# A change to a kernel

A Trainium2 kernel in raw Bass. Each change is traced through the code before it is run; then its result is given, and at the end why.

## The inputs

The reference program's inputs, by name, type and shape:

~~~text
x: float32 [8, 1024, 128]
adj: int32 [8, 1024, 1024]
L0_gnn_W: float32 [256, 128]
L0_gnn_b: float32 [128]
L0_ffn_hl_w: float32 [4, 32, 128]
L0_ffn_hl_b: float32 [4, 32]
L0_ffn_wq: float32 [4, 4, 32, 32]
L0_ffn_wk: float32 [4, 32, 32]
L0_ffn_wv: float32 [4, 32, 32]
L0_ffn_gate_w: float32 [4, 4, 128]
L0_ffn_gate_b: float32 [4, 4]
L0_ffn_ln_g: float32 [32]
L0_ffn_ln_b: float32 [32]
L0_ffn_fc1_w: float32 [32, 32]
L0_ffn_fc1_b: float32 [32]
L0_ffn_fc2_w: float32 [32, 32]
L0_ffn_fc2_b: float32 [32]
L0_ffn_fnorm_g: float32 [32]
L0_ffn_fnorm_b: float32 [32]
L0_ffn_fgate_w: float32 [4, 128]
~~~

## The kernel

This version passes the check below. Parts that the changes do not touch are left out, as marked.

~~~python
import concourse.bass as bass
from concourse import mybir
from contextlib import ExitStack
def build(nc, x, adj, gnn_w, gnn_b, hl_t, hl_brow, hl_bcol, wq_t, wk_t, wv_t, gate_t, gate_b,
          ln_g, ln_b, fc1_t, fc1_b, fc2_t, fc2_b, fn_g, fn_b, fgate_t, out):
    F32, F32R, BF16 = mybir.dt.float32, mybir.dt.float32r, mybir.dt.bfloat16
    U32, I32 = mybir.dt.uint32, mybir.dt.int32
    ALU = mybir.AluOpType
    ACT = mybir.ActivationFunctionType
    AX = mybir.AxisListType
    B, N, C = x.shape
    P = 128
    T = N // P
    NH, NE, D = 4, 4, 32
    TOP = 25
    ROUNDS = -(-(TOP + 1) // 8)
    TN = N + 8
    NEG = -1.0e30
    SCALE = float(D) ** 0.5
    EPS1, EPS2 = 1e-5, 1e-8
    TILES = B * T
    IDX = 16
    NP = 8
    SPLIT = [[(0, 4), (4, 8)] for b in range(B)]
    BLOCKS = [(b, lo, hi) for b in range(B) for lo, hi in SPLIT[b]]
    NB = len(BLOCKS)
    JOBS = [(f, n) for f in range(NB) for n in range(NH)]
    NJ = len(JOBS)
    first_block = {b: min(f for f in range(NB) if BLOCKS[f][0] == b) for b in range(B)}
    last_block = {b: max(f for f in range(NB) if BLOCKS[f][0] == b) for b in range(B)}
    width = lambda f: P * (BLOCKS[f][2] - BLOCKS[f][1])
    def max_units(f):
        units = []
        for i in range(BLOCKS[f][1], BLOCKS[f][2]):
            cols = P * (i + 1)
            seg = next(s for s in (128, 256, 512, 1024) if cols <= s)
            k = min(NE, 1024 // seg)
            units += [(i, e, k, cols, seg) for e in range(0, NE, k)]
        return units
    MAXU = [(j, *u) for j in range(NJ) for u in max_units(JOBS[j][0])]
    max_from = {}
    for u, (j, *_) in enumerate(MAXU):
        max_from.setdefault(j, u)
    max_from[NJ] = len(MAXU)
    GROUPS, EXPU, group_from, unit_from = [], [], {}, {}
    for j, (f, n) in enumerate(JOBS):
        b, lo, hi = BLOCKS[f]
        group_from[j] = len(GROUPS)
# ... lines 49 to 57 left out
    group_from[NJ], unit_from[len(GROUPS)] = len(GROUPS), len(EXPU)
    unit_end = lambda j: unit_from[group_from[j + 1]]
    TIMES = []
    def at(tau, *stage):
        TIMES.append((tau, len(TIMES), stage))
    GATHER, GATHER0 = 31.3, 25.0
    gathered = lambda g: GATHER0 + GATHER * (g + 1)
    COL_US = 0.00316
    RANK = 2 * ROUNDS + 2
    AGG = 5
# ... lines 68 to 77 left out
        t0 = gathered(T * b - 1) - (25 if b else 20)
# ... lines 79 to 81 left out
    start, end, ready = {}, {}, {}
    for f, (b, lo, hi) in enumerate(BLOCKS):
        a = gathered(T * b + hi - 1) + 7
        for d, name in ((-12, "row_load"), (-6, "xn_t"), (-5, "xn_c"), (0.3, "agg_t"), (1, "agg_c"), (2, "gnn"),
                        (3, "x2"), (4, "x2_store"), (4, "stat"), (5.5, "rstd"), (6.5, "nm"),
                        (7, "norm"), (8.5, "xn2_t"), (9.5, "xn2_c"), (10.5, "sx"), (11.5, "sx_c"),
                        (13, "sx_lo"), (13.5, "sx_store"), (13, "v"), (14, "v_c")):
            at(a + d, name, f)
        ready[f] = a + 14
        for n in range(NH):
            j = NH * f + n
            q = max(ready[f] + 2 * n, start.get(j - 2, 0) + 2)
            for d, name in ((0, "q"), (0.7, "q_hi"), (1.4, "q_lo"), (2, "q_store"), (5, "qk_load")):
# ... lines 95 to 100 left out
            for u in range(len(units)):
                at(start[j] - 5 - room * (len(units) - u) / len(units), "max", max_from[j] + u)
# ... lines 103 to 107 left out
            for g in range(group_from[j], group_from[j + 1]):
# ... lines 109 to 112 left out
                at(t + 3.3, "den", g)
            end[j] = t
            for d, name in ((4, "out_o"), (4, "out_d"), (5.5, "lg"), (6.5, "gate1"), (8, "gate_ex"),
                            (9, "gate2"), (10.3, "gr_t"), (11, "gr_c"), (12, "gt"), (13, "og"),
                            (14.2, "mix"), (15, "mix_c")):
                at(t + d, name, j)
        at(end[NH * f + NH - 1] + 16, "mix_store", f)
    TAIL = (("t_load", -4), ("t_yc", 0), ("t_a1", 0.8), ("t_v1", 2.5), ("t_a2", 3.2), ("t_d1", 5),
            ("t_a3", 6), ("t_h1", 7.5), ("t_a4", 8.3), ("t_d2", 9.3), ("t_h2", 10.5), ("t_a5", 11.3),
            ("t_d3", 12.3), ("t_zc", 13.5), ("t_a6", 14.3), ("t_v2", 16), ("t_a7", 16.8),
            ("t_d4", 18.5), ("t_a8", 19.5), ("t_lg", 21), ("t_d5", 22), ("t_a9", 23), ("t_d6", 24),
            ("t_rw", 25), ("t_d7", 26.5), ("t_store", 28))
    RES_BLOCKS = [f for f in range(NB) if BLOCKS[f][0] < NH]
    t0 = 0
    for f in range(NB):
        need_res = [r for r in RES_BLOCKS if BLOCKS[r][1] < BLOCKS[f][2] and BLOCKS[f][1] < BLOCKS[r][2]]
        t0 = max(t0 + 32, end[NH * f + NH - 1] + 22, max(ready[r] for r in need_res) + 10)
        for name, d in TAIL:
            at(t0 + d, name, f)
    ORDER = [stage for _, _, stage in sorted(TIMES)]
    G_KINDS = ("xn_t", "agg_t", "gnn", "xn2_t", "sx", "v", "q", "row_t", "lg", "gr_t", "gt", "mix",
               "t_yc", "t_v1", "t_h1", "t_h2", "t_zc", "t_v2", "t_lg", "t_rw")
    G_USES = [s for s in ORDER if s[0] in G_KINDS]
    G_AT = {s: k for k, s in enumerate(G_USES)}
# ... lines 137 to 139 left out
    table = [nc.dram_tensor(f"table{b}", (TN, C), F32, kind="Internal").ap() for b in range(B)]
    table_v = [table[b][0:N, :].rearrange("(t p) c -> p t c", p=P) for b in range(B)]
    x2_d = rows(nc.dram_tensor("x2_rows", (B, N, C), F32, kind="Internal").ap())
    mix_d = nc.dram_tensor("mixed_cols", (NB, P, 512), F32, kind="Internal").ap()
    sx_d = nc.dram_tensor("sx_cols", (2, 3, P, 512), F32, kind="Internal").ap()
    q_d = nc.dram_tensor("q_cols", (2, 2, P, 512), F32, kind="Internal").ap()
    ctx = ExitStack()
    with ctx:
        sb = lambda name, shape, dt=F32: ctx.enter_context(nc.sbuf_tensor(name, shape, dt))
        sem = lambda name: ctx.enter_context(nc.semaphore(name))
        ident = sb("ident", [P, P])
        identb = sb("identb", [P, P], BF16)
        mask_qk = sb("mask_qk", [P, P], BF16)
        mask_kq = sb("mask_kq", [P, P], BF16)
        ones_row = sb("ones_row", [1, P])
        ones_den = sb("ones_den", [P, D])
        head_avg = sb("head_avg", [P, P])
        centre = sb("centre", [P, P])
        pick = sb("pick", [P, NE])
# ... lines 159 to 167 left out
        w_in = sb("w_in", [D, 8, NE, D])
        w_turned = sb("w_turned", [P, 2, NH * D])
        w_m = sb("w_m", [P, NE * D])
        w_v = sb("w_v", [P, NH * D])
        w_gate = sb("w_gate", [P, NH, NE])
        b_gate = sb("b_gate", [P, NH, NE])
        LG = NE * NE + NE
        w_gx = sb("w_gx", [P, NH, LG])
        w_dx = sb("w_dx", [P, NH, LG])
# ... lines 177 to 182 left out
        rstd, nmr = sb("rstd", [P, T]), sb("nmr", [P, T])
        xn = sb("xn", [P, T, C])
        adj_t = [sb(f"adj_t{i}", [P, N], I32) for i in range(2)]
        score = sb("score", [P, N])
# ... lines 187 to 192 left out
        agg_t, xn_t = sb("agg_t", [P, 512]), sb("xn_t", [P, 512])
        x2 = [sb(f"x2_{i}", [P, 4, C]) for i in range(2)]
# ... lines 195 to 197 left out
        xn2_t = sb("xn2_t", [P, 512])
        sx = [sb(f"sx{i}", [P, 512]) for i in range(2)]
        sx_hl = sb("sx_hl", [P, 2, 512], F32R)
        resid = sb("resid", [P, N])
        k_st = sb("k_st", [97, NH, N], F32R)
        v_sb = [sb(f"v_sb{i}", [P, T, NH * D]) for i in range(2)]
        q_hl = sb("q_hl", [P, 2, 512], F32R)
        q_st = [sb(f"q_st{i}", [97, NE, 512], F32R) for i in range(3)]
        rep = [sb(f"rep{i}", [P, 512]) for i in range(2)]
        mx = [sb(f"mx{i}", [P, NE, 4]) for i in range(2)]
        mrow = sb("mrow", [NE * 4, P], F32R)
        probs = [sb(f"probs{i}", [P, 512]) for i in range(NP)]
        o_t, den_t, og = sb("o_t", [P, 512]), sb("den_t", [P, 512]), sb("og", [P, 512])
        rden, lg_s, lg_e, gs, gr = (sb(k, [P, 4, NE]) for k in ("rden", "lg_s", "lg_e", "gs", "gr"))
        part_lg, lg = sb("part_lg", [P, 4, NE, NE]), sb("lg", [P, 4, NE])
        g4 = sb("g4", [P, 3, 4])
        gr_t = sb("gr_t", [NE * 4, P])
# ... lines 215 to 219 left out
        MX = ctx.enter_context(nc.psum_tensor("MX", [P, 1024], F32))
        ST = [ctx.enter_context(nc.psum_tensor(f"ST{i}", [P, 512], F32)) for i in range(2)]
        PVO = ctx.enter_context(nc.psum_tensor("PVO", [P, 512], F32))
        PVD = ctx.enter_context(nc.psum_tensor("PVD", [P, 512], F32))
        G = [ctx.enter_context(nc.psum_tensor(f"G{i}", [P, 512], F32)) for i in range(2)]
        gbank = lambda *stage: G[G_AT[stage] % 2]
        consts, masks, w_loaded, zeroed = sem("consts"), sem("masks"), sem("w_loaded"), sem("zeroed")
# ... lines 227 to 234 left out
        xnt_pe, xnt_act, aggt_pe, aggt_act = sem("xnt_pe"), sem("xnt_act"), sem("aggt_pe"), sem("aggt_act")
        gnn_pe, x2_dve, x2_stored = sem("gnn_pe"), sem("x2_dve"), sem("x2_stored")
# ... lines 237 to 245 left out
        mx_pe, mx_dve = sem("mx_pe"), sem("mx_dve")
        row_pe, row_act, row_in = sem("row_pe"), sem("row_act"), sem("row_in")
        st_pe, exp_act, pv_pe = sem("st_pe"), sem("exp_act"), sem("pv_pe")
        ot_dve, den_act = sem("ot_dve"), sem("den_act")
        lg_pe, gate_dve, gate_act = sem("lg_pe"), sem("gate_dve"), sem("gate_act")
# ... lines 251 to 254 left out
        T_PE = ["t_yc", "t_v1", "t_h1", "t_h2", "t_zc", "t_v2", "t_lg", "t_rw"]
        T_ACT = ["yc", "sq", "l1", "s1", "fx", "r1", "r2", "zc", "sz", "l2", "s2", "fo", "ex"]
        T_DVE = ["yn", "z1", "z2", "zn", "lm", "ls", "su", "re", "gs", "om", "out"]
        GATE = ["rd", "pl", "sl", "max", "sub", "sum", "rec", "gs", "gr"]
# ... lines 259 to 261 left out
        gate_at = lambda j, k: len(GATE) * j + GATE.index(k) + 1
        RANKED = 2 * ROUNDS
        N_LOADS = 3 + 1 + 4 + 3 * 4 + 4 + 4 * 6
        def g_freed(stage):
            kind, k = stage
            return {
                "xn_t": (xnt_act, k + 1), "agg_t": (aggt_act, k + 1), "gnn": (x2_dve, k + 1),
                "xn2_t": (xn2t_act, k + 1), "sx": (sx_act, 2 * (k + 1)), "v": (v_act, k + 1),
                "q": (q_dve, k + 1), "row_t": (row_act, k + 1), "lg": (gate_dve, gate_at(k, "pl")),
                "gr_t": (grt_act, k + 1), "gt": (og_dve, k + 1), "mix": (mix_act, k + 1),
                "t_yc": (tail_act, t_act(k, "sq")), "t_v1": (tail_act, t_act(k, "l1")),
                "t_h1": (tail_act, t_act(k, "r1")), "t_h2": (tail_act, t_act(k, "r2")),
                "t_zc": (tail_act, t_act(k, "sz")), "t_v2": (tail_act, t_act(k, "l2")),
                "t_lg": (tail_dve, t_dve(k, "ls")), "t_rw": (tail_dve, t_dve(k, "om")),
            }[kind]
        block = ctx.enter_context(nc.Block())
        def wait(e, s, value):
            if value > 0:
                e.wait_ge(s, value)
        @block.sync
        def _(sp):
            def setup():
                load = lambda dst, src: sp.dma_start(dst, src).then_inc(w_loaded, 16)
                load(w_gnn[:, :, :], gnn_w.rearrange("(a p) o -> p a o", p=P))
                load(w_hl[:, :], hl_t)
                load(b_hl[:, :], hl_brow.rearrange("a (p c) -> (a p) c", c=1))
                load(w_in[:, 0:4, :, :], wq_t.rearrange("d (n e) o -> d n e o", e=NE))
                for e in range(NE):
                    load(w_in[:, 4:8, e, :], wk_t)
                sp.wait_ge(consts, 1)
                for n in range(NH):
                    q = slice(D * n, D * n + D)
                    load(w_v[q, q], wv_t[:, n, :])
                    load(w_fc1[q, q], fc1_t)
                    load(w_fc2[q, q], fc2_t)
                load(w_gate[:, :, :], gate_t)
                load(b_gate[:, :, :], gate_b.partition_broadcast(P))
                load(w_fg[:, :], fgate_t)
                load(b_gnn[:, :], gnn_b)
                for name, src in (("ln_g", ln_g), ("ln_b", ln_b), ("fc1_b", fc1_b),
                                  ("fc2_b", fc2_b), ("fn_g", fn_g), ("fn_b", fn_b)):
                    for r in range(4):
                        load(cols[name][D * r:D * r + D, :], src)
# ... lines 305 to 402 left out
        def _(pool):
# ... lines 404 to 416 left out
            pool.memset(ones_den[:, :], 1.0)
            pool.memset(pick[:, :], 0.0)
# ... lines 419 to 422 left out
            for m in (ident, identb):
                pool.affine_select(out=m[:, :], in_=m[:, :], compare_op=ALU.not_equal, fill=1.0,
                                   base=0, pattern=[[-1, P]], channel_multiplier=1).then_inc(masks, 1)
            pool.affine_select(out=pick[:, :], in_=pick[:, :], compare_op=ALU.not_equal, fill=1.0,
                               base=0, pattern=[[-D, NE]], channel_multiplier=1).then_inc(masks, 1)
            pool.affine_select(out=mask_qk[:, :], in_=mask_qk[:, :], compare_op=ALU.is_ge, fill=NEG,
                               base=0, pattern=[[-1, P]], channel_multiplier=1).then_inc(masks, 1)
            pool.affine_select(out=mask_kq[:, :], in_=mask_kq[:, :], compare_op=ALU.is_ge, fill=NEG,
                               base=0, pattern=[[1, P]], channel_multiplier=-1).then_inc(masks, 1)
            pool.affine_select(out=spread[:, :, :].rearrange("p t (e d) -> p t e d", d=D),
                               in_=spread[:, :, :].rearrange("p t (e d) -> p t e d", d=D),
                               compare_op=ALU.not_equal, fill=1.0, base=0,
                               pattern=[[-4, 4], [-1, NE], [0, D]], channel_multiplier=1).then_inc(masks, 1)
            pool.wait_ge(masks, 7)
            for r in range(4):
                q = slice(D * r, D * r + D)
                pool.memset(head_avg[q, q], 1.0 / D).then_inc(masks, 1)
            pool.wait_ge(masks, 11)
            pool.memset(k_st[96:97, :, :].bitcast(F32), 1.0).then_inc(masks, 1)
            pool.wait_ge(masks, 12)
# ... lines 443 to 454 left out
        def _(act):
            act.preload_act_table_set("natural_log_exp_and_others")
            act.wait_ge(consts, 1)
            def setup():
                act.wait_ge(w_turn_pe, 1)
                act.activation(w_turned[:, :, :].rearrange("p a c -> p (a c)"), MX[:, 0:2 * P], ACT.Copy)\
                   .then_inc(w_turn_act, 1)
                act.wait_ge(w_turn_pe, 2)
                for e, ps in enumerate((*ST, PVO, PVD)):
                    last = act.activation(w_m[:, D * e:D * e + D], ps[:, 0:D], ACT.Copy)
                last.then_inc(w_turn_act, 1)
                act.wait_ge(w_loaded, 16 * N_LOADS)
            for kind, k, *more in ORDER:
# ... lines 468 to 535 left out
                elif kind == "row_c":
                    m = NE * width(JOBS[k][0]) // P
                    act.wait_ge(row_pe, k + 1)
                    wait(act, row_in, 16 * k)
                    act.activation(mrow[0:m, :], gbank("row_t", k)[0:m, 0:P], ACT.Copy, scale=-1.0)\
                       .then_inc(row_act, 1)
                elif kind == "score":
                    g, e, ne, w = EXPU[k]
                    act.wait_ge(st_pe, k + 1)
                    if k >= NP:
                        act.wait_ge(pv_pe, EXPU[k - NP][0] + 1)
                    act.activation(probs[k % NP][:, 0:ne * w], ST[k % 2][:, 0:ne * w], ACT.Exp, scale=SCALE)\
                       .then_inc(exp_act, 1)
                elif kind == "out_d":
                    w = width(JOBS[k][0])
                    act.wait_ge(pv_pe, group_from[k + 1])
                    wait(act, lg_pe, k)
                    act.activation(den_t[:, 0:w], PVD[:, 0:w], ACT.Copy).then_inc(den_act, 1)
                elif kind == "gate_ex":
                    nt = width(JOBS[k][0]) // P
                    act.wait_ge(gate_dve, gate_at(k, "sub"))
                    act.activation(lg_e[:, 0:nt, :], lg_s[:, 0:nt, :], ACT.Exp).then_inc(gate_act, 1)
                elif kind == "gr_c":
# ... lines 559 to 603 left out
        def _(pe):
            mm = pe.matmul
            def opened(*stage):
                k = G_AT[stage]
                if k >= 2:
                    pe.wait_ge(*g_freed(G_USES[k - 2]))
                return G[k % 2]
            def turn(ps, src, tiles):
                for t in range(tiles):
                    m = pe.transpose(ps[:, t * P:(t + 1) * P], src[:, t, :], ident[:, :])
                return m
            pe.wait_ge(w_loaded, 16 * N_LOADS)
            pe.wait_ge(masks, 12)
            pe.wait_ge(w_ready, 1)
            for n in range(NH):
                pe.transpose(MX[:, n * D:(n + 1) * D], w_in[:, n, :, :].rearrange("p e o -> p (e o)"),
                             ident[0:D, 0:D])
                m = pe.transpose(MX[:, P + n * D:P + (n + 1) * D],
# ... lines 622 to 624 left out
            for n in range(NH):
                for e, ps in enumerate((*ST, PVO, PVD)):
                    q = slice(D * e, D * e + D)
                    m = mm(ps[D * n:D * n + D, 0:D], w_turned[q, 0, n * D:(n + 1) * D],
# ... lines 629 to 631 left out
            for kind, k, *more in ORDER:
# ... lines 633 to 673 left out
                elif kind == "max":
# ... lines 675 to 679 left out
                    wait(pe, mx_dve, k)
                    for e in range(e0, e0 + ne):
                        base = seg * (e - e0)
                        for c in range(0, n_cols, 512):
                            w = min(512, n_cols - c)
                            diag = c + w == n_cols
                            m = mm(MX[:, base + c:base + c + w], q_st[j % 3][0:96, e, t * P:(t + 1) * P],
                                   k_st[0:96, n, c:c + w], start=True, stop=not diag)
                        m = mm(MX[:, base + n_cols - P:base + n_cols], identb[:, :], mask_qk[:, :],
                               start=False, stop=True)
                    m.then_inc(mx_pe, 1)
                elif kind == "row_t":
                    m = NE * width(JOBS[k][0]) // P
                    ps = opened("row_t", k)
                    pe.wait_ge(mx_dve, max_from[k + 1])
                    pe.transpose(ps[0:m, 0:P], mx[k % 2][:, :, 0:m // NE], ident[:, :])\
                      .then_inc(row_pe, 1)
                elif kind == "score":
# ... lines 698 to 702 left out
                    wait(pe, exp_act, k - 1)
                    for e in range(e0, e0 + ne):
                        c = w * (e - e0)
                        m = mm(ST[k % 2][:, c:c + w], k_st[0:97, n, kt * P:(kt + 1) * P],
                               q_st[j % 3][0:97, e, off:off + w], start=True, stop=not diag)
                        if diag:
                            m = mm(ST[k % 2][:, c:c + P], identb[:, :], mask_kq[:, :], start=False, stop=True)
                    m.then_inc(st_pe, 1)
                elif kind == "pv":
# ... lines 712 to 717 left out
                    for u in range(unit_from[k], unit_from[k + 1]):
                        for i in range(EXPU[u][2]):
                            e = EXPU[u][1] + i
                            mm(PVO[D * e:D * e + D, off:off + w], v_sb[BLOCKS[f][0] % 2][:, kt, n * D:(n + 1) * D],
                               probs[u % NP][:, w * i:w * (i + 1)], start=kt == 0, stop=ends)
                elif kind == "den":
                    j, kt, off, w, _, ends = GROUPS[k]
                    if kt == 0:
                        wait(pe, den_act, j)
                    for u in range(unit_from[k], unit_from[k + 1]):
                        for i in range(EXPU[u][2]):
                            e = EXPU[u][1] + i
                            m = mm(PVD[D * e:D * e + D, off:off + w], ones_den[:, :],
                                   probs[u % NP][:, w * i:w * (i + 1)], start=kt == 0, stop=ends)
                    m.then_inc(pv_pe, 1)
                elif kind == "lg":
                    f, n = JOBS[k]
                    ps = opened("lg", k)
                    pe.wait_ge(ot_dve, k + 1)
                    pe.wait_ge(den_act, k + 1)
                    for t in range(width(f) // P):
                        c = slice(t * P, (t + 1) * P)
                        mm(ps[:, t * LG:(t + 1) * LG], o_t[:, c], w_gx[:, n, :], start=True, stop=False)
                        m = mm(ps[:, t * LG:(t + 1) * LG], den_t[:, c], w_dx[:, n, :], start=False, stop=True)
                    m.then_inc(lg_pe, 1)
                elif kind == "gr_t":
                    m = NE * width(JOBS[k][0]) // P
# ... lines 745 to 799 left out
        def _(dve):
            dve.wait_ge(masks, 1)
            dve.tensor_copy(prio[:, :], score[:, :].bitcast(I32)).then_inc(rank_dve, 1)
            dve.wait_ge(rank_dve, 1)
            def setup():
                dve.wait_ge(masks, 11)
                dve.wait_ge(w_loaded, 16 * N_LOADS)
                dve.tensor_tensor(centre[:, :], ident[:, :], head_avg[:, :], ALU.subtract)
                for e in range(NE):
                    q = slice(D * e, D * e + D)
                    dve.tensor_copy(stack[q, :], ident[q, q])
                    dve.tensor_copy(w_gx[q, :, 0:16].rearrange("p n (g e) -> p n g e", e=NE)[:, :, :, e], w_gate[q, :, :])
                    dve.tensor_scalar(w_dx[:, :, 0:16].rearrange("p n (g e) -> p n g e", e=NE)[:, :, :, e],
                                      b_gate[:, :, :], pick[:, e:e + 1], 1.0 / NE, ALU.mult, ALU.mult)
                for n in range(NH):
                    last = dve.tensor_copy(w_dx[:, n, 16:20], pick[:, :])
                last.then_inc(w_ready, 1)
            def moments(src, st, m, tiles, s, base):
                for t in range(tiles):
                    last = dve.bn_stats(st[:, t, :], src[:, t, :])
                last.then_inc(s, 1)
                dve.wait_ge(s, base + 1)
                for t in range(tiles):
                    last = dve.bn_aggr(m[:, t, :], st[:, t, :])
                last.then_inc(s, 1)
            def over(small, like):
                return small.unsqueeze(len(small.shape)).broadcast_to(like)
            for kind, k, *more in ORDER:
# ... lines 828 to 904 left out
                elif kind == "max":
# ... lines 906 to 908 left out
                    src = MX[:, 0:ne * seg].rearrange("p (e c) -> p e c", c=seg)[:, :, 0:n_cols]
                    dve.tensor_reduce(mx[j % 2][:, e0:e0 + ne, t], src, AX.X, ALU.max).then_inc(mx_dve, 1)
                elif kind == "out_o":
                    w = width(JOBS[k][0])
                    dve.wait_ge(pv_pe, group_from[k + 1])
                    dve.wait_ge(rep_in[k % 2], 64 * (k // 2 + 1))
                    wait(dve, lg_pe, k)
                    wait(dve, og_dve, k)
                    dve.scalar_tensor_tensor(o_t[:, 0:w], rep[k % 2][:, 0:w], 0.0, PVO[:, 0:w],
                                             ALU.not_equal, ALU.mult).then_inc(ot_dve, 1)
                elif kind == "gate1":
                    nt = width(JOBS[k][0]) // P
                    dve.wait_ge(lg_pe, k + 1)
                    lgs = gbank("lg", k)[:, 0:nt * LG].rearrange("p (t c) -> p t c", c=LG)
                    dve.reciprocal(rden[:, 0:nt, :], lgs[:, :, NE * NE:LG]).then_inc(gate_dve, 1)
                    dve.wait_ge(gate_dve, gate_at(k, "rd"))
                    dve.tensor_tensor(part_lg[:, 0:nt, :, :],
                                      lgs[:, :, 0:NE * NE].rearrange("p t (g e) -> p t g e", e=NE),
                                      rden[:, 0:nt, :].unsqueeze(2).broadcast_to([P, nt, NE, NE]), ALU.mult)\
                       .then_inc(gate_dve, 1)
                    dve.wait_ge(gate_dve, gate_at(k, "pl"))
                    dve.tensor_reduce(lg[:, 0:nt, :], part_lg[:, 0:nt, :, :], AX.X, ALU.add).then_inc(gate_dve, 1)
                    dve.wait_ge(gate_dve, gate_at(k, "sl"))
                    dve.tensor_reduce(g4[:, 0, 0:nt], lg[:, 0:nt, :], AX.X, ALU.max).then_inc(gate_dve, 1)
                    dve.wait_ge(gate_dve, gate_at(k, "max"))
                    dve.tensor_tensor(lg_s[:, 0:nt, :], lg[:, 0:nt, :], over(g4[:, 0, 0:nt], [P, nt, NE]),
                                      ALU.subtract).then_inc(gate_dve, 1)
                elif kind == "gate2":
                    nt = width(JOBS[k][0]) // P
# ... lines 938 to 952 left out
                    dve.tensor_tensor(og[:, 0:w], o_t[:, 0:w], gbank("gt", k)[:, 0:w], ALU.mult).then_inc(og_dve, 1)
# ... lines 954 to 988 left out
                    dve.tensor_tensor(flat, gbank("t_rw", k)[:, 0:w].rearrange("p (g d) -> p g d", d=D),
                                      over(tl[:, 2, 0:nt, :].rearrange("p t n -> p (t n)"), [P, nt * NH, D]),
                                      ALU.mult).then_inc(tail_dve, 1)
                    dve.wait_ge(tail_dve, t_dve(k, "om"))
                    dve.tensor_tensor(to[:, 0:nt, :], to[:, 0:nt, :], tx[:, 0:nt, :], ALU.add).then_inc(tail_dve, 1)
def kernel(x, adj, L0_gnn_W, L0_gnn_b, L0_ffn_hl_w, L0_ffn_hl_b, L0_ffn_wq, L0_ffn_wk, L0_ffn_wv,
# ... lines 995 to 1002 left out
    ne = np.asarray(L0_ffn_wq).shape[1]
# ... lines 1004 to 1018 left out
    args = [nc.dram_tensor(f"in_{k}", v.shape, mybir.dt.from_np(v.dtype), kind="ExternalInput").ap()
            for k, v in ins.items()]
    out = nc.dram_tensor("out", ins["x"].shape, mybir.dt.float32, kind="ExternalOutput").ap()
# ... lines 1022 to 1025 left out
~~~

## The check

Each version is built for the chip and then run in the instruction-level simulator with its race detector on. The run must end, and the outputs must be finite and agree with the reference within bounds. A version can fail by a data race, a semaphore race, a deadlock, NaN or inf, wrong values, a read of memory that it has not written, or a refusal by the build. The simulator fills memory that was never written with NaN and refuses most reads of bytes that still belong to an earlier tile.

## Change 1, to the kernel above

~~~diff
--- before.py
+++ after.py
@@ -99,7 +99,9 @@
             start[j] = max(end.get(j - 1, 0), begin + need + 5)
             room = start[j] - 5 - max(begin, start[j] - 5 - 2.5 * need)
             for u in range(len(units)):
-                at(start[j] - 5 - room * (len(units) - u) / len(units), "max", max_from[j] + u)
+                t = start[j] - 5 - room * (len(units) - u) / len(units)
+                at(t, "max", max_from[j] + u)
+                at(t + 1.6, "total", max_from[j] + u)
             at(start[j] - 4.2, "row_t", j)
             at(start[j] - 3.6, "row_c", j)
             at(start[j] - 3, "row_in", j)
@@ -110,27 +112,27 @@
                     at(t, "score", u)
                     t += COL_US * EXPU[u][2] * EXPU[u][3]
                 at(t + 1.7, "pv", g)
-                at(t + 3.3, "den", g)
             end[j] = t
-            for d, name in ((4, "out_o"), (4, "out_d"), (5.5, "lg"), (6.5, "gate1"), (8, "gate_ex"),
-                            (9, "gate2"), (10.3, "gr_t"), (11, "gr_c"), (12, "gt"), (13, "og"),
-                            (14.2, "mix"), (15, "mix_c")):
+            for d, name in ((3, "out_o"), (4.5, "lg"), (5.7, "gate1"), (7.7, "gate_ex"),
+                            (9, "gate2"), (10.8, "gr_t"), (11.6, "gr_c"), (13, "gt"), (14, "og"),
+                            (15.5, "mix"), (16.5, "mix_c")):
                 at(t + d, name, j)
-        at(end[NH * f + NH - 1] + 16, "mix_store", f)
-    TAIL = (("t_load", -4), ("t_yc", 0), ("t_a1", 0.8), ("t_v1", 2.5), ("t_a2", 3.2), ("t_d1", 5),
-            ("t_a3", 6), ("t_h1", 7.5), ("t_a4", 8.3), ("t_d2", 9.3), ("t_h2", 10.5), ("t_a5", 11.3),
-            ("t_d3", 12.3), ("t_zc", 13.5), ("t_a6", 14.3), ("t_v2", 16), ("t_a7", 16.8),
-            ("t_d4", 18.5), ("t_a8", 19.5), ("t_lg", 21), ("t_d5", 22), ("t_a9", 23), ("t_d6", 24),
-            ("t_rw", 25), ("t_d7", 26.5), ("t_store", 28))
+        at(end[NH * f + NH - 1] + 18, "mix_store", f)
+    TAIL = (("t_load", -4), ("t_yc", 0), ("t_a1", 1), ("t_v1", 3.5), ("t_a2", 4.5), ("t_d1", 7),
+            ("t_a3", 8.5), ("t_h1", 11), ("t_a4", 12), ("t_d2", 13.5), ("t_h2", 15.5), ("t_a5", 16.5),
+            ("t_d3", 18), ("t_zc", 20), ("t_a6", 21.2), ("t_v2", 24), ("t_a7", 25), ("t_d4", 27.5),
+            ("t_a8", 29), ("t_lg", 31.5), ("t_d5", 32.7), ("t_a9", 34), ("t_d6", 35.2), ("t_rw", 36),
+            ("t_d7", 38), ("t_store", 40))
     RES_BLOCKS = [f for f in range(NB) if BLOCKS[f][0] < NH]
     t0 = 0
     for f in range(NB):
         need_res = [r for r in RES_BLOCKS if BLOCKS[r][1] < BLOCKS[f][2] and BLOCKS[f][1] < BLOCKS[r][2]]
-        t0 = max(t0 + 32, end[NH * f + NH - 1] + 22, max(ready[r] for r in need_res) + 10)
+        t0 = max(t0 + 42, end[NH * f + NH - 1] + 24, max(ready[r] for r in need_res) + 10)
         for name, d in TAIL:
             at(t0 + d, name, f)
     ORDER = [stage for _, _, stage in sorted(TIMES)]
-    G_KINDS = ("xn_t", "agg_t", "gnn", "xn2_t", "sx", "v", "q", "row_t", "lg", "gr_t", "gt", "mix",
+    BANKS = 3
+    G_KINDS = ("score", "xn_t", "agg_t", "gnn", "xn2_t", "sx", "v", "q", "row_t", "lg", "gr_t", "gt", "mix",
                "t_yc", "t_v1", "t_h1", "t_h2", "t_zc", "t_v2", "t_lg", "t_rw")
     G_USES = [s for s in ORDER if s[0] in G_KINDS]
     G_AT = {s: k for k, s in enumerate(G_USES)}
@@ -152,10 +154,8 @@
         mask_qk = sb("mask_qk", [P, P], BF16)
         mask_kq = sb("mask_kq", [P, P], BF16)
         ones_row = sb("ones_row", [1, P])
-        ones_den = sb("ones_den", [P, D])
         head_avg = sb("head_avg", [P, P])
         centre = sb("centre", [P, P])
-        pick = sb("pick", [P, NE])
         stack = sb("stack", [P, D])
         spread = sb("spread", [NE * 4, 4, P])
         prio = sb("prio", [P, N])
@@ -171,9 +171,8 @@
         w_v = sb("w_v", [P, NH * D])
         w_gate = sb("w_gate", [P, NH, NE])
         b_gate = sb("b_gate", [P, NH, NE])
-        LG = NE * NE + NE
+        LG = NE * NE
         w_gx = sb("w_gx", [P, NH, LG])
-        w_dx = sb("w_dx", [P, NH, LG])
         w_fc1 = sb("w_fc1", [P, P])
         w_fc2 = sb("w_fc2", [P, P])
         w_fg = sb("w_fg", [P, NH])
@@ -204,12 +203,13 @@
         q_hl = sb("q_hl", [P, 2, 512], F32R)
         q_st = [sb(f"q_st{i}", [97, NE, 512], F32R) for i in range(3)]
         rep = [sb(f"rep{i}", [P, 512]) for i in range(2)]
-        mx = [sb(f"mx{i}", [P, NE, 4]) for i in range(2)]
+        mx = [sb(f"mx{i}", [P, NE, 4], F32R) for i in range(2)]
+        den = [sb(f"den{i}", [P, 4, NE]) for i in range(2)]
         mrow = sb("mrow", [NE * 4, P], F32R)
         probs = [sb(f"probs{i}", [P, 512]) for i in range(NP)]
-        o_t, den_t, og = sb("o_t", [P, 512]), sb("den_t", [P, 512]), sb("og", [P, 512])
+        o_t, og = sb("o_t", [P, 512]), sb("og", [P, 512])
         rden, lg_s, lg_e, gs, gr = (sb(k, [P, 4, NE]) for k in ("rden", "lg_s", "lg_e", "gs", "gr"))
-        part_lg, lg = sb("part_lg", [P, 4, NE, NE]), sb("lg", [P, 4, NE])
+        part_lg, lg_0, lg = sb("part_lg", [P, 4, NE, NE]), sb("lg_0", [P, 4, NE]), sb("lg", [P, 4, NE])
         g4 = sb("g4", [P, 3, 4])
         gr_t = sb("gr_t", [NE * 4, P])
         mixed = [sb(f"mixed{i}", [P, 512]) for i in range(2)]
@@ -217,12 +217,10 @@
                                           ("m", "yc", "sq", "rs", "fx", "r", "z"))
         tx, to = sb("t_x", [P, 4, C]), sb("t_o", [P, 4, C])
         tl, t4 = sb("t_l", [P, 3, 4, NH]), sb("t_4", [P, 3, 4])
-        MX = ctx.enter_context(nc.psum_tensor("MX", [P, 1024], F32))
-        ST = [ctx.enter_context(nc.psum_tensor(f"ST{i}", [P, 512], F32)) for i in range(2)]
+        MX = [ctx.enter_context(nc.psum_tensor(f"MX{i}", [P, 1024], F32)) for i in range(2)]
         PVO = ctx.enter_context(nc.psum_tensor("PVO", [P, 512], F32))
-        PVD = ctx.enter_context(nc.psum_tensor("PVD", [P, 512], F32))
-        G = [ctx.enter_context(nc.psum_tensor(f"G{i}", [P, 512], F32)) for i in range(2)]
-        gbank = lambda *stage: G[G_AT[stage] % 2]
+        G = [ctx.enter_context(nc.psum_tensor(f"G{i}", [P, 512], F32)) for i in range(BANKS)]
+        gbank = lambda *stage: G[G_AT[stage] % BANKS]
         consts, masks, w_loaded, zeroed = sem("consts"), sem("masks"), sem("w_loaded"), sem("zeroed")
         w_ready, w_turn_pe, w_turn_act = sem("w_ready"), sem("w_turn_pe"), sem("w_turn_act")
         x_in, pre_dve, pre_act, normed = sem("x_in"), sem("pre_dve"), sem("pre_act"), sem("normed")
@@ -255,7 +253,7 @@
         T_PE = ["t_yc", "t_v1", "t_h1", "t_h2", "t_zc", "t_v2", "t_lg", "t_rw"]
         T_ACT = ["yc", "sq", "l1", "s1", "fx", "r1", "r2", "zc", "sz", "l2", "s2", "fo", "ex"]
         T_DVE = ["yn", "z1", "z2", "zn", "lm", "ls", "su", "re", "gs", "om", "out"]
-        GATE = ["rd", "pl", "sl", "max", "sub", "sum", "rec", "gs", "gr"]
+        GATE = ["rd", "pl", "sl", "lb", "max", "sub", "sum", "rec", "gs", "gr"]
         t_pe = lambda f, k: len(T_PE) * f + T_PE.index(k) + 1
         t_act = lambda f, k: len(T_ACT) * f + T_ACT.index(k) + 1
         t_dve = lambda f, k: len(T_DVE) * f + T_DVE.index(k) + 1
@@ -265,7 +263,7 @@
         def g_freed(stage):
             kind, k = stage
             return {
-                "xn_t": (xnt_act, k + 1), "agg_t": (aggt_act, k + 1), "gnn": (x2_dve, k + 1),
+                "score": (exp_act, k + 1), "xn_t": (xnt_act, k + 1), "agg_t": (aggt_act, k + 1), "gnn": (x2_dve, k + 1),
                 "xn2_t": (xn2t_act, k + 1), "sx": (sx_act, 2 * (k + 1)), "v": (v_act, k + 1),
                 "q": (q_dve, k + 1), "row_t": (row_act, k + 1), "lg": (gate_dve, gate_at(k, "pl")),
                 "gr_t": (grt_act, k + 1), "gt": (og_dve, k + 1), "mix": (mix_act, k + 1),
@@ -414,8 +412,6 @@
             pool.memset(mask_qk[:, :], 0.0)
             pool.memset(mask_kq[:, :], 0.0)
             pool.memset(ones_row[:, :], 1.0)
-            pool.memset(ones_den[:, :], 1.0)
-            pool.memset(pick[:, :], 0.0)
             pool.memset(spread[:, :, :], 0.0)
             pool.memset(w_gx[:, :, :], 0.0)
             pool.memset(head_avg[:, :], 0.0).then_inc(consts, 1)
@@ -423,8 +419,6 @@
             for m in (ident, identb):
                 pool.affine_select(out=m[:, :], in_=m[:, :], compare_op=ALU.not_equal, fill=1.0,
                                    base=0, pattern=[[-1, P]], channel_multiplier=1).then_inc(masks, 1)
-            pool.affine_select(out=pick[:, :], in_=pick[:, :], compare_op=ALU.not_equal, fill=1.0,
-                               base=0, pattern=[[-D, NE]], channel_multiplier=1).then_inc(masks, 1)
             pool.affine_select(out=mask_qk[:, :], in_=mask_qk[:, :], compare_op=ALU.is_ge, fill=NEG,
                                base=0, pattern=[[-1, P]], channel_multiplier=1).then_inc(masks, 1)
             pool.affine_select(out=mask_kq[:, :], in_=mask_kq[:, :], compare_op=ALU.is_ge, fill=NEG,
@@ -433,13 +427,13 @@
                                in_=spread[:, :, :].rearrange("p t (e d) -> p t e d", d=D),
                                compare_op=ALU.not_equal, fill=1.0, base=0,
                                pattern=[[-4, 4], [-1, NE], [0, D]], channel_multiplier=1).then_inc(masks, 1)
-            pool.wait_ge(masks, 7)
+            pool.wait_ge(masks, 6)
             for r in range(4):
                 q = slice(D * r, D * r + D)
                 pool.memset(head_avg[q, q], 1.0 / D).then_inc(masks, 1)
+            pool.wait_ge(masks, 10)
+            pool.memset(k_st[96:97, :, :].bitcast(F32), 1.0).then_inc(masks, 1)
             pool.wait_ge(masks, 11)
-            pool.memset(k_st[96:97, :, :].bitcast(F32), 1.0).then_inc(masks, 1)
-            pool.wait_ge(masks, 12)
             pool.wait_ge(zeroed, 16 * B)
             for kind, k, *more in ORDER:
                 if kind == "gather":
@@ -457,11 +451,12 @@
             act.wait_ge(consts, 1)
             def setup():
                 act.wait_ge(w_turn_pe, 1)
-                act.activation(w_turned[:, :, :].rearrange("p a c -> p (a c)"), MX[:, 0:2 * P], ACT.Copy)\
+                act.activation(w_turned[:, :, :].rearrange("p a c -> p (a c)"), PVO[:, 0:2 * P], ACT.Copy)\
                    .then_inc(w_turn_act, 1)
                 act.wait_ge(w_turn_pe, 2)
-                for e, ps in enumerate((*ST, PVO, PVD)):
-                    last = act.activation(w_m[:, D * e:D * e + D], ps[:, 0:D], ACT.Copy)
+                for e in range(NE):
+                    last = act.activation(w_m[:, D * e:D * e + D], MX[e // 2][:, 512 * (e % 2):512 * (e % 2) + D],
+                                          ACT.Copy, scale=SCALE)
                 last.then_inc(w_turn_act, 1)
                 act.wait_ge(w_loaded, 16 * N_LOADS)
             for kind, k, *more in ORDER:
@@ -537,20 +532,28 @@
                     m = NE * width(JOBS[k][0]) // P
                     act.wait_ge(row_pe, k + 1)
                     wait(act, row_in, 16 * k)
-                    act.activation(mrow[0:m, :], gbank("row_t", k)[0:m, 0:P], ACT.Copy, scale=-1.0)\
+                    act.activation(mrow[0:m, :], gbank("row_t", k)[0:m, 0:P], ACT.Copy)\
                        .then_inc(row_act, 1)
                 elif kind == "score":
                     g, e, ne, w = EXPU[k]
                     act.wait_ge(st_pe, k + 1)
                     if k >= NP:
                         act.wait_ge(pv_pe, EXPU[k - NP][0] + 1)
-                    act.activation(probs[k % NP][:, 0:ne * w], ST[k % 2][:, 0:ne * w], ACT.Exp, scale=SCALE)\
+                    act.activation(probs[k % NP][:, 0:ne * w], gbank("score", k)[:, 0:ne * w], ACT.Exp)\
                        .then_inc(exp_act, 1)
-                elif kind == "out_d":
-                    w = width(JOBS[k][0])
-                    act.wait_ge(pv_pe, group_from[k + 1])
-                    wait(act, lg_pe, k)
-                    act.activation(den_t[:, 0:w], PVD[:, 0:w], ACT.Copy).then_inc(den_act, 1)
+                elif kind == "total":
+                    j, i, e0, ne, n_cols, seg = MAXU[k]
+                    t = i - BLOCKS[JOBS[j][0]][1]
+                    act.wait_ge(mx_dve, k + 1)
+                    if k == max_from[j] and j >= 2:
+                        act.wait_ge(gate_dve, gate_at(j - 2, "rd"))
+                    for e in range(e0, e0 + ne):
+                        base = seg * (e - e0)
+                        last = act.activation(MX[k % 2][:, base:base + n_cols],
+                                              MX[k % 2][:, base:base + n_cols], ACT.Exp,
+                                              bias=mx[j % 2][:, e, t:t + 1].bitcast(F32),
+                                              accum_out=den[j % 2][:, t, e:e + 1])
+                    last.then_inc(den_act, 1)
                 elif kind == "gate_ex":
                     nt = width(JOBS[k][0]) // P
                     act.wait_ge(gate_dve, gate_at(k, "sub"))
@@ -605,27 +608,27 @@
             mm = pe.matmul
             def opened(*stage):
                 k = G_AT[stage]
-                if k >= 2:
-                    pe.wait_ge(*g_freed(G_USES[k - 2]))
-                return G[k % 2]
+                if k >= BANKS:
+                    pe.wait_ge(*g_freed(G_USES[k - BANKS]))
+                return G[k % BANKS]
             def turn(ps, src, tiles):
                 for t in range(tiles):
                     m = pe.transpose(ps[:, t * P:(t + 1) * P], src[:, t, :], ident[:, :])
                 return m
             pe.wait_ge(w_loaded, 16 * N_LOADS)
-            pe.wait_ge(masks, 12)
+            pe.wait_ge(masks, 11)
             pe.wait_ge(w_ready, 1)
             for n in range(NH):
-                pe.transpose(MX[:, n * D:(n + 1) * D], w_in[:, n, :, :].rearrange("p e o -> p (e o)"),
+                pe.transpose(PVO[:, n * D:(n + 1) * D], w_in[:, n, :, :].rearrange("p e o -> p (e o)"),
                              ident[0:D, 0:D])
-                m = pe.transpose(MX[:, P + n * D:P + (n + 1) * D],
+                m = pe.transpose(PVO[:, P + n * D:P + (n + 1) * D],
                                  w_in[:, 4 + n, :, :].rearrange("p e o -> p (e o)"), ident[0:D, 0:D])
             m.then_inc(w_turn_pe, 1)
             pe.wait_ge(w_turn_act, 1)
             for n in range(NH):
-                for e, ps in enumerate((*ST, PVO, PVD)):
+                for e in range(NE):
                     q = slice(D * e, D * e + D)
-                    m = mm(ps[D * n:D * n + D, 0:D], w_turned[q, 0, n * D:(n + 1) * D],
+                    m = mm(MX[e // 2][D * n:D * n + D, 512 * (e % 2):512 * (e % 2) + D], w_turned[q, 0, n * D:(n + 1) * D],
                            w_turned[q, 1, n * D:(n + 1) * D], start=True, stop=True)
             m.then_inc(w_turn_pe, 1)
             pe.wait_ge(w_turn_act, 2)
@@ -677,22 +680,23 @@
                     t = i - BLOCKS[f][1]
                     if k == max_from[j]:
                         pe.wait_ge(qk_in[j % 3], 96 * (j // 3 + 1))
-                    wait(pe, mx_dve, k)
+                    wait(pe, den_act, k - 1)
+                    ps = MX[k % 2]
                     for e in range(e0, e0 + ne):
                         base = seg * (e - e0)
                         for c in range(0, n_cols, 512):
                             w = min(512, n_cols - c)
                             diag = c + w == n_cols
-                            m = mm(MX[:, base + c:base + c + w], q_st[j % 3][0:96, e, t * P:(t + 1) * P],
+                            m = mm(ps[:, base + c:base + c + w], q_st[j % 3][0:96, e, t * P:(t + 1) * P],
                                    k_st[0:96, n, c:c + w], start=True, stop=not diag)
-                        m = mm(MX[:, base + n_cols - P:base + n_cols], identb[:, :], mask_qk[:, :],
+                        m = mm(ps[:, base + n_cols - P:base + n_cols], identb[:, :], mask_qk[:, :],
                                start=False, stop=True)
                     m.then_inc(mx_pe, 1)
                 elif kind == "row_t":
                     m = NE * width(JOBS[k][0]) // P
                     ps = opened("row_t", k)
                     pe.wait_ge(mx_dve, max_from[k + 1])
-                    pe.transpose(ps[0:m, 0:P], mx[k % 2][:, :, 0:m // NE], ident[:, :])\
+                    pe.transpose(ps[0:m, 0:P], mx[k % 2][:, :, 0:m // NE].bitcast(F32), ident[:, :])\
                       .then_inc(row_pe, 1)
                 elif kind == "score":
                     g, e0, ne, w = EXPU[k]
@@ -700,13 +704,13 @@
                     f, n = JOBS[j]
                     if k == unit_from[group_from[j]]:
                         pe.wait_ge(row_in, 16 * (j + 1))
-                    wait(pe, exp_act, k - 1)
+                    ps = opened("score", k)
                     for e in range(e0, e0 + ne):
                         c = w * (e - e0)
-                        m = mm(ST[k % 2][:, c:c + w], k_st[0:97, n, kt * P:(kt + 1) * P],
+                        m = mm(ps[:, c:c + w], k_st[0:97, n, kt * P:(kt + 1) * P],
                                q_st[j % 3][0:97, e, off:off + w], start=True, stop=not diag)
                         if diag:
-                            m = mm(ST[k % 2][:, c:c + P], identb[:, :], mask_kq[:, :], start=False, stop=True)
+                            m = mm(ps[:, c:c + P], identb[:, :], mask_kq[:, :], start=False, stop=True)
                     m.then_inc(st_pe, 1)
                 elif kind == "pv":
                     j, kt, off, w, _, ends = GROUPS[k]
@@ -718,27 +722,16 @@
                     for u in range(unit_from[k], unit_from[k + 1]):
                         for i in range(EXPU[u][2]):
                             e = EXPU[u][1] + i
-                            mm(PVO[D * e:D * e + D, off:off + w], v_sb[BLOCKS[f][0] % 2][:, kt, n * D:(n + 1) * D],
+                            m = mm(PVO[D * e:D * e + D, off:off + w], v_sb[BLOCKS[f][0] % 2][:, kt, n * D:(n + 1) * D],
                                probs[u % NP][:, w * i:w * (i + 1)], start=kt == 0, stop=ends)
-                elif kind == "den":
-                    j, kt, off, w, _, ends = GROUPS[k]
-                    if kt == 0:
-                        wait(pe, den_act, j)
-                    for u in range(unit_from[k], unit_from[k + 1]):
-                        for i in range(EXPU[u][2]):
-                            e = EXPU[u][1] + i
-                            m = mm(PVD[D * e:D * e + D, off:off + w], ones_den[:, :],
-                                   probs[u % NP][:, w * i:w * (i + 1)], start=kt == 0, stop=ends)
                     m.then_inc(pv_pe, 1)
                 elif kind == "lg":
                     f, n = JOBS[k]
                     ps = opened("lg", k)
                     pe.wait_ge(ot_dve, k + 1)
-                    pe.wait_ge(den_act, k + 1)
                     for t in range(width(f) // P):
                         c = slice(t * P, (t + 1) * P)
-                        mm(ps[:, t * LG:(t + 1) * LG], o_t[:, c], w_gx[:, n, :], start=True, stop=False)
-                        m = mm(ps[:, t * LG:(t + 1) * LG], den_t[:, c], w_dx[:, n, :], start=False, stop=True)
+                        m = mm(ps[:, t * LG:(t + 1) * LG], o_t[:, c], w_gx[:, n, :], start=True, stop=True)
                     m.then_inc(lg_pe, 1)
                 elif kind == "gr_t":
                     m = NE * width(JOBS[k][0]) // P
@@ -802,17 +795,14 @@
             dve.tensor_copy(prio[:, :], score[:, :].bitcast(I32)).then_inc(rank_dve, 1)
             dve.wait_ge(rank_dve, 1)
             def setup():
-                dve.wait_ge(masks, 11)
+                dve.wait_ge(masks, 10)
                 dve.wait_ge(w_loaded, 16 * N_LOADS)
                 dve.tensor_tensor(centre[:, :], ident[:, :], head_avg[:, :], ALU.subtract)
                 for e in range(NE):
                     q = slice(D * e, D * e + D)
                     dve.tensor_copy(stack[q, :], ident[q, q])
-                    dve.tensor_copy(w_gx[q, :, 0:16].rearrange("p n (g e) -> p n g e", e=NE)[:, :, :, e], w_gate[q, :, :])
-                    dve.tensor_scalar(w_dx[:, :, 0:16].rearrange("p n (g e) -> p n g e", e=NE)[:, :, :, e],
-                                      b_gate[:, :, :], pick[:, e:e + 1], 1.0 / NE, ALU.mult, ALU.mult)
-                for n in range(NH):
-                    last = dve.tensor_copy(w_dx[:, n, 16:20], pick[:, :])
+                    last = dve.tensor_copy(w_gx[q, :, :].rearrange("p n (g e) -> p n g e", e=NE)[:, :, :, e],
+                                           w_gate[q, :, :])
                 last.then_inc(w_ready, 1)
             def moments(src, st, m, tiles, s, base):
                 for t in range(tiles):
@@ -906,8 +896,8 @@
                     j, i, e0, ne, n_cols, seg = MAXU[k]
                     t = i - BLOCKS[JOBS[j][0]][1]
                     dve.wait_ge(mx_pe, k + 1)
-                    src = MX[:, 0:ne * seg].rearrange("p (e c) -> p e c", c=seg)[:, :, 0:n_cols]
-                    dve.tensor_reduce(mx[j % 2][:, e0:e0 + ne, t], src, AX.X, ALU.max).then_inc(mx_dve, 1)
+                    src = MX[k % 2][:, 0:ne * seg].rearrange("p (e c) -> p e c", c=seg)[:, :, 0:n_cols]
+                    dve.tensor_reduce(mx[j % 2][:, e0:e0 + ne, t], src, AX.X, ALU.max, negate=True).then_inc(mx_dve, 1)
                 elif kind == "out_o":
                     w = width(JOBS[k][0])
                     dve.wait_ge(pv_pe, group_from[k + 1])
@@ -918,17 +908,21 @@
                                              ALU.not_equal, ALU.mult).then_inc(ot_dve, 1)
                 elif kind == "gate1":
                     nt = width(JOBS[k][0]) // P
+                    dve.wait_ge(den_act, max_from[k + 1])
+                    dve.reciprocal(rden[:, 0:nt, :], den[k % 2][:, 0:nt, :]).then_inc(gate_dve, 1)
                     dve.wait_ge(lg_pe, k + 1)
-                    lgs = gbank("lg", k)[:, 0:nt * LG].rearrange("p (t c) -> p t c", c=LG)
-                    dve.reciprocal(rden[:, 0:nt, :], lgs[:, :, NE * NE:LG]).then_inc(gate_dve, 1)
+                    lgs = gbank("lg", k)[:, 0:nt * LG].rearrange("p (t g e) -> p t g e", g=NE, e=NE)
                     dve.wait_ge(gate_dve, gate_at(k, "rd"))
-                    dve.tensor_tensor(part_lg[:, 0:nt, :, :],
-                                      lgs[:, :, 0:NE * NE].rearrange("p t (g e) -> p t g e", e=NE),
+                    dve.tensor_tensor(part_lg[:, 0:nt, :, :], lgs,
                                       rden[:, 0:nt, :].unsqueeze(2).broadcast_to([P, nt, NE, NE]), ALU.mult)\
                        .then_inc(gate_dve, 1)
                     dve.wait_ge(gate_dve, gate_at(k, "pl"))
-                    dve.tensor_reduce(lg[:, 0:nt, :], part_lg[:, 0:nt, :, :], AX.X, ALU.add).then_inc(gate_dve, 1)
+                    dve.tensor_reduce(lg_0[:, 0:nt, :], part_lg[:, 0:nt, :, :], AX.X, ALU.add).then_inc(gate_dve, 1)
+                    n = JOBS[k][1]
                     dve.wait_ge(gate_dve, gate_at(k, "sl"))
+                    dve.tensor_tensor(lg[:, 0:nt, :], lg_0[:, 0:nt, :],
+                                      b_gate[:, n:n + 1, :].broadcast_to([P, nt, NE]), ALU.add).then_inc(gate_dve, 1)
+                    dve.wait_ge(gate_dve, gate_at(k, "lb"))
                     dve.tensor_reduce(g4[:, 0, 0:nt], lg[:, 0:nt, :], AX.X, ALU.max).then_inc(gate_dve, 1)
                     dve.wait_ge(gate_dve, gate_at(k, "max"))
                     dve.tensor_tensor(lg_s[:, 0:nt, :], lg[:, 0:nt, :], over(g4[:, 0, 0:nt], [P, nt, NE]),
~~~

### Trace

1. The diff, hunk by hunk.
 - Schedule: each max unit gets a "total" stage 1.6 later. The "den" and "out_d" stages go, the offsets of the gate and tail stages move, and gate1 is now at end+5.7.
 - BANKS = 3, and "score" joins G_KINDS.
 - SBUF: ones_den, pick, w_dx and den_t go. den[2] and lg_0 come, mx becomes F32R, and LG becomes 16.
 - PSUM: MX[2] of two banks each, PVO, and G[3].
 - GATE gains "lb". g_freed gains "score".
 - Pool: one mask increment fewer, with the counts 7/11/12 becoming 6/10/11.
 - ACT setup reads PVO and MX, and w_m takes SCALE. row_c loses scale=-1. Score reads a G bank. "total" is new and increments den_act.
 - PE: opened() uses BANKS, setup uses PVO and MX, max waits on den_act, pv increments pv_pe, and lg does one matmul per tile.
 - DVE: setup is shorter, max is negated into mx, and gate1 takes den and adds b_gate.

2. PSUM space. MX is 2 × 4 KiB = 4 banks, PVO 1 and G 3, which makes 8. The old layout was 2+2+1+1+2 = 8. It fits.

3. Setup. PVO[:, 0:256] takes the transposes, and ACT copies the same columns after w_turn_pe 1. The second pass writes MX[e//2] at 512*(e%2), so each e has its own bank, and ACT reads those columns after w_turn_pe 2. PE then waits `pe.wait_ge(w_turn_act, 2)`. Closed by that wait.

4. Masks. The visible increments are ident, identb, mask_qk, mask_kq and spread, with one more implied in the omitted lines: the old total of 7 included pick. Six, then +4 = 10, +1 = 11. DVE waits 10 and PE waits 11. The counts agree.

5. Arithmetic. w_m carries SCALE, so both score products are scaled, and Exp drops its scale. The max is negated at the reduce, so row_c needs no -1. The bias of "total" is the same negated max. Masked entries are near -1e30 and their exponentials are 0. The old bias term summed b_gate/NE over the NE experts after division by den, which is b_gate; "lb" now adds b_gate once. w_gx is [P, NH, 16], zeroed by Pool and filled by DVE for all 16 columns. Values agree on paper.

6. "total" operands. ACT reads and writes fp32 PSUM in place. Up to 1024 columns span two banks in one instruction, which the old DVE reduce also spanned, and the Trainium skill's advanced-details page says one instruction may read several banks. bias is a [P,1] F32 view of mx, written by DVE and covered by `act.wait_ge(mx_dve, k + 1)`. den[j%2] is written for every t and e of the job before gate1, which waits `den_act >= max_from[k+1]`. No read comes before its write.

7. Reuse of MX[k%2]. PE's max k waits den_act >= k-1, so total k-2 has finished, and that total followed DVE's max k-2. No race. Reuse of mx[j%2]: the first max of job j is behind totals up to k-2, and job j-1 has six or more units, so every total of j-2 is done. row_t of j-2 is earlier on PE, and the PSUM and tensor pages of the Trainium skill say matmuls complete in program order. Closed.

8. Reuse of den[j%2]. `if k == max_from[j] and j >= 2: act.wait_ge(gate_dve, gate_at(j - 2, "rd"))` orders it. Does this wait point backwards in ORDER for every job? "rd" is inside gate1 of job j-2, at end[j-2]+5.7 on DVE's queue. The first max and total of job j lie at the start of the window: `start[j] - 5 - room`, where room is start[j]-5 - max(begin, start[j]-5-2.5*need). The lines that define begin and need are left out.

9. Times for a lower block (tiles 0..3), steady state within a block. Score columns per expert are 512+384+256+128 = 1280, times 4 is 5120, times 0.00316 is about 16.2. If start[j-1] = end[j-2], then start[j] is about start[j-1]+16.2 and the window ends at start[j-1]+11.2. Max units: i=0 one, i=1 one, i=2 two, i=3 two, so six. need covers 5120 columns; reducing them on DVE at one per 0.96 GHz cycle takes 5.3 plus overheads, so 2.5*need is at least about 13. That alone would let the window open at about start[j-1]-2, unless begin is later.
 With the opening at start[j-1]-2, units come 2.2 apart: u=0 at -2, u=1 at +0.2, u=2 at +2.4, u=3 at +4.6. gate1 of j-2 is at +5.7. Even with begin = start[j-1], u=2 is at about +3.7, still before +5.7.

10. Queues with that order, k0 = max_from[j].
 - ACT reaches total k0 and waits for "rd" of j-2.
 - PE issues max k0 (totals to k0-2 needed) and max k0+1 (totals to k0-1 needed). Max k0+2 waits den_act >= k0+1, which needs total k0.
 - DVE runs max k0 and k0+1, then waits in max k0+2 for mx_pe k0+3. gate1 of j-2 stands behind it on DVE.
 - So total k0 waits for gate1, gate1 stands behind max k0+2, and max k0+2 waits for total k0. This is a closed cycle.
 In addition, ACT stuck at total k0 holds back the score exponentials behind it. If total k0 comes before the last scores of j-2, out_o of j-2 never gets its pv_pe either.

11. Upper block (tiles 4..7). Columns are 4*512+1280 = 3328, times 4, about 42. There are 16 units. With the window opening near start[j-1], u=2 falls at about 37*2/16 = 4.6, again before 5.7. A smaller 2.5*need could move it later. Job n=2 of the first block is already a case: its j-2 is n=0 and start of n=1 is likely end of n=0. Before the change no max stage waited on a gate, so nothing printed suggests begin held max back until gate1 of j-2.

12. Other places. G rotation over three banks: row_t, lg and gt are freed 0.6 to 1.2 later and t_rw 2 later, while scores of 512 columns come 1.6 apart. Three uses followed by a DVE stage inside such a gap would be needed to lock, which is possible but rarer. pv_pe moves to the last pv matmul; ot_dve still covers o_t for lg, and the waits on den_act in "lg" and "den" went with den_t. gate1 issues the reciprocal before the lg wait, which does not help, since its queue position is the obstacle. "pl" alone reads the lg bank, so g_freed is right.

13. Weighing. Values, masks, banks and buffers hold. The one wait added against queue order is that of "total" on gate1 of job j-2, and with the printed times the third max unit of a job tends to stand before that gate1 on DVE, which closes a cycle. It would stop every run, since ORDER is fixed at build. What could rescue it is an omitted begin that is late enough. The forecast is a deadlock.

Verdict before the run: it deadlocks (chance of passing: 30 in 100).

### Result

The version deadlocked.

~~~text
DeadlockException: Deadlock detected!
simulate(): machine quiescent with 26 timeline(s) still parked — deadlock:
  core 0 I-14534: parked on SemWait { wait: SyncWait { sync_type: semaphore, id: 160, ant_name: Some("den_act"), wait_mode: sem_ge_imm, wait_value: Some(13), wait_reg: None }, receive_overhead_ns: 29 }
  core 0 I-210: parked on SemWait { wait: SyncWait { sync_type: semaphore, id: 144, ant_name: Some("q_dve"), wait_mode: sem_ge_imm, wait_value: Some(4), wait_reg: None }, receive_overhead_ns: 0 }
  core 0 I-2539: parked on SemWait { wait: SyncWait { sync_type: semaphore, id: 119, ant_name: Some("agg_dve"), wait_mode: sem_ge_imm, wait_value: Some(30), wait_reg: None }, receive_overhead_ns: 8 }
  core 0 I-26793: parked on SemWait { wait: SyncWait { sync_type: semaphore, id: 143, ant_name: Some("q_act"), wait_mode: sem_ge_imm, wait_value: Some(4), wait_reg: None }, receive_overhead_ns: 7 }
[cut]
~~~

## Trying a fix

Step 10 found it. PE's max 14 (12 is max_from[2]) parks at den_act 13, which total 12 must supply. Total 12 waits for gate1 of job 0, likely behind max 14 on DVE. A third den buffer moves that wait back one job and keeps the totals early.

~~~diff
--- before.py
+++ after.py
@@ -205,5 +205,5 @@
         rep = [sb(f"rep{i}", [P, 512]) for i in range(2)]
         mx = [sb(f"mx{i}", [P, NE, 4], F32R) for i in range(2)]
-        den = [sb(f"den{i}", [P, 4, NE]) for i in range(2)]
+        den = [sb(f"den{i}", [P, 4, NE]) for i in range(3)]
         mrow = sb("mrow", [NE * 4, P], F32R)
         probs = [sb(f"probs{i}", [P, 512]) for i in range(NP)]
@@ -546,6 +546,6 @@
                     t = i - BLOCKS[JOBS[j][0]][1]
                     act.wait_ge(mx_dve, k + 1)
-                    if k == max_from[j] and j >= 2:
-                        act.wait_ge(gate_dve, gate_at(j - 2, "rd"))
+                    if k == max_from[j] and j >= 3:
+                        act.wait_ge(gate_dve, gate_at(j - 3, "rd"))
                     for e in range(e0, e0 + ne):
                         base = seg * (e - e0)
@@ -553,5 +553,5 @@
                                               MX[k % 2][:, base:base + n_cols], ACT.Exp,
                                               bias=mx[j % 2][:, e, t:t + 1].bitcast(F32),
-                                              accum_out=den[j % 2][:, t, e:e + 1])
+                                              accum_out=den[j % 3][:, t, e:e + 1])
                     last.then_inc(den_act, 1)
                 elif kind == "gate_ex":
@@ -910,5 +910,5 @@
                     nt = width(JOBS[k][0]) // P
                     dve.wait_ge(den_act, max_from[k + 1])
-                    dve.reciprocal(rden[:, 0:nt, :], den[k % 2][:, 0:nt, :]).then_inc(gate_dve, 1)
+                    dve.reciprocal(rden[:, 0:nt, :], den[k % 3][:, 0:nt, :]).then_inc(gate_dve, 1)
                     dve.wait_ge(lg_pe, k + 1)
                     lgs = gbank("lg", k)[:, 0:nt * LG].rearrange("p (t g e) -> p t g e", g=NE, e=NE)
~~~

The first total of job j now waits for gate1 of job j-3, scheduled at or before start[j-2]+5.7. The maxima of job j likely begin no earlier than start[j-1]-5, about eleven units after start[j-2], so the wait points back in ORDER. One small tile fits where den_t left. A rotation lock over the three G banks, or a total placed after the max two units later, could still show. Chance of passing: 77 in 100.

The patched version deadlocked.

~~~text
DeadlockException: Deadlock detected!
simulate(): machine quiescent with 13 timeline(s) still parked — deadlock:
  Core 0: PE waits for ACT, ACT waits for PE.
  Core 0: PE is stuck at I-20505 (Matmult, kernel.py:710): xnt_act (Sem122) is 9 and must be >= 10. ACT I-10785 (Activation, kernel.py:481) would add 1, but comes 3 instructions after I-10781, where ACT is stuck; 6 more instructions would add to it.
  Core 0: ACT is stuck at I-10781 (EventSemaphore, just before kernel.py:542): st_pe (Sem156) is 627 and must be >= 628. PE I-20508 (Matmult, kernel.py:713) would add 1, but comes 3 instructions after I-20505, where PE is stuck; 588 more instructions would add to it.
[cut]
~~~

### A second try, on top of the first

The den cycle is gone; another fault that it hid now shows. PE waits for xnt_act 10, the release of ("xn_t", 9), inside opened() of score 627, whose st_pe increment is the 628th. ACT stands at that score, and the activation behind it would release the bank. So ORDER holds xn_t 9, two other G uses, score 627, then xn_c 9. The taus of xn_t and xn_c are 1 apart, and nothing stops three later uses from falling between. The change set it off by putting scores into G_KINDS with BANKS = 3. A repair has to place every releasing stage ahead of the third later use. Moving only releasing stages leaves G_USES and the banks as they are. MX[k % 2] has the same shape: total k-2 must precede max k.

~~~diff
--- before.py
+++ after.py
@@ -137,4 +137,28 @@
     G_USES = [s for s in ORDER if s[0] in G_KINDS]
     G_AT = {s: k for k, s in enumerate(G_USES)}
+    FREED_IN = {"xn_t": ("xn_c",), "agg_t": ("agg_c",), "gnn": ("x2",), "xn2_t": ("xn2_c",),
+                "sx": ("sx_c", "sx_lo"), "v": ("v_c",), "q": ("q_hi", "q_lo"), "row_t": ("row_c",),
+                "lg": ("gate1",), "gr_t": ("gr_c",), "gt": ("og",), "mix": ("mix_c",),
+                "t_yc": ("t_a1",), "t_v1": ("t_a2",), "t_h1": ("t_a4",), "t_h2": ("t_a5",),
+                "t_zc": ("t_a6",), "t_v2": ("t_a7",), "t_lg": ("t_d5",), "t_rw": ("t_d7",)}
+    def released(order):
+        known, seen, moved, out = set(order), set(), set(), []
+        for s in order:
+            need = []
+            if G_AT.get(s, 0) >= BANKS:
+                kind, k = G_USES[G_AT[s] - BANKS]
+                need += [(name, k) for name in FREED_IN.get(kind, ())]
+            if s[0] == "max":
+                need.append(("total", s[1] - 2))
+            for r in need:
+                if r in known and r not in seen:
+                    seen.add(r)
+                    moved.add(r)
+                    out.append(r)
+            if s not in moved:
+                seen.add(s)
+                out.append(s)
+        return out
+    ORDER = released(ORDER)
     rows = lambda a: a.rearrange("b (t p) c -> b p t c", p=P)
     x_v, out_v = rows(x), rows(out)
~~~

Each G use now comes after the stage that frees its bank, and each max after the total of two units before, so those waits point back in ORDER. The moved stages follow their own producers, and the G rotation stays as it was. The mapping of sx, q and the tail stages rests on left-out code, and a moved stage could meet a further wait or lose an order that a buffer relied on. Chance of passing: 77 in 100.

The patched version passed the check.

The run ended, so neither cycle closes any more; the waits themselves are still in the code. The patched version was not run on a chip. The second try's "A repair has to place every releasing stage ahead of the third later use" is too strict, and so is its "must precede" for "total". That placement is enough. A lock needs more: the release, or work that it waits for, must also stand behind a stage that cannot finish before the later use. It cures the faults and keeps the change, giving up some issue freedom: a moved stage now stands ahead of others on its queue. `FREED_IN` for `sx`, `q` and the tail guesses at left-out handlers, and several of its other entries also rest on stage names whose handlers are not printed. Whether `sx_lo` releases a bank, no run tested alone. Later offset changes need that map to be right, and it does not cover every wait: `released` does not place the first "total" of job j after "gate1" of job j-3, so that order still rests on the offsets.

## Why change 1 failed

The rule comes from the code's waits and the PSUM page of the Trainium skill: ScalarE and VectorE queues are strict FIFO, so a wait may only name work that needs nothing queued behind it. Before the change no "max" waited for a gate, there was no "total", and scores had their own `ST` banks, outside the rotation. In the rotation, a use waits for the release of the use `BANKS` places earlier, so that release must not need anything that comes only after the use. A chip would hang too (not run).

The trace in hindsight. The forecast of a deadlock was right, and step 10 decided it. Steps 8 and 9 rested on the left-out begin and need; the first result puts the stop at job 2, since `den_act` never reached 13. Its printed lines do not show where ACT stands, or that DVE stands at max 14. One timeline is parked on `q_act` 4, so DVE may have stopped at another stage ahead of "gate1" of job 0. With the third `den` buffer the run no longer stopped there, which bears out the wait of total 12 on that gate.

Step 12 named the other fault and called it "possible but rarer", and asked for "Three uses followed by a DVE stage" to make a lock. That condition is false: the bank that locked was freed by ACT, and ACT stood at a score, with the release scheduled one time unit after the use: `xn_c` at -5 behind `xn_t` at -6. Step 13's "The one wait added against queue order" is therefore false, since opened() for scores adds such waits as well. The first fault hid this one, and the patched version had to answer both.

To carry over. When a double-buffered result adds a wait on a consumer two jobs back, or more stages join a bank rotation, place each releasing stage in every engine's fixed order against the stages queued behind the new wait, and check that none of them must finish before the release can run.
